# A change to a kernel

A Trainium2 kernel in Tile for eight cores. Each change is traced through the code before it is run; then its result is given, and at the end why.

## The inputs

From the reference program:

~~~python
kernel_name = 'mk_decoder_preln_d1_seqx_r8_ab15ef'
~~~

The reference program's inputs, by name, type and shape, before any split over the cores:

~~~text
x: bfloat16 [64, 64, 256]
ctx_512: bfloat16 [64, 64, 64]
L0_attn_Wq: bfloat16 [16, 256, 16]
L0_attn_bq: bfloat16 [16, 16]
L0_attn_Wk: bfloat16 [4, 256, 16]
L0_attn_bk: bfloat16 [4, 16]
L0_attn_Wv: bfloat16 [4, 256, 16]
L0_attn_bv: bfloat16 [4, 16]
L0_xattn_Wc: bfloat16 [256, 256]
L0_xattn_bc: bfloat16 [256]
L0_ffn_gate_weight: bfloat16 [64, 256]
L0_ffn_Wg: bfloat16 [64, 176, 256]
L0_ffn_Wu: bfloat16 [64, 176, 256]
L0_ffn_Wd: bfloat16 [64, 256, 176]
L0_ffn_Sg: bfloat16 [352, 256]
L0_ffn_Su: bfloat16 [352, 256]
L0_ffn_Sd: bfloat16 [256, 352]
~~~

## The kernel

This version passes the check below.

~~~python
import numpy as np
import ml_dtypes
import concourse.tile as tile
from concourse import bass, mybir
from concourse.libnrt import ArmIdentity, get_fabric
BF = mybir.dt.bfloat16
F32 = mybir.dt.float32
F16 = mybir.dt.float16
I32 = mybir.dt.int32
ALU = mybir.AluOpType
AF = mybir.ActivationFunctionType
AX = mybir.AxisListType
GROUPS = [list(range(8))]
NT = 4
WLOW = 150
SKEW = 12
NEG = -1.0e30
def input_shard_spec():
    c = ("core_a", "core_b", "hbm")
    return {
        "L0_ffn_Wg": (c, None, None),
        "L0_ffn_Wu": (c, None, None),
        "L0_ffn_Wd": (c, None, None),
    }
def enc(u):
    return np.where(u < 2048, u - 2048, u - 2047)
class Blob:
    def __init__(self):
        self.parts = []
        self.at = {}
        self.n = 0
    def add(self, name, arr):
        a = np.zeros((128, arr.shape[1]), np.float32)
        a[: arr.shape[0]] = arr
        self.parts.append(a)
        self.at[name] = (self.n, arr.shape[0], arr.shape[1])
        self.n += arr.shape[1]
    def array(self):
        return np.concatenate(self.parts, axis=1)
def make_blobs():
    p = np.arange(128)
    f0, b0, f1, h1 = Blob(), Blob(), Blob(), Blob()
    f0.add("ident_f", np.eye(128))
    gm = np.zeros((128, 4))
    gm[p, (p % 64) // 16] = 0.25
    f0.add("gmask", gm)
    vm = np.zeros((128, 2))
    vm[p, p // 64] = 1.0
    f0.add("vmask", vm)
    b0.add("idup", (p[:, None] % 64 == p[None, :] % 64).astype(np.float32))
    q = np.arange(64)
    mq = np.where(q[None, :] > q[:, None], NEG, 0.0)
    b0.add("maskq", np.tile(mq, (2, 1)))
    mk = np.where(q[:, None] > q[None, :], NEG, 0.0)
    b0.add("maskk", np.tile(mk, (2, 1)))
    sel = np.zeros((128, 2, 2, 128))
    for half in range(2):
        for m in range(2):
            for pp in range(2):
                for g2 in range(2):
                    sel[64 * half + m * 4 + 2 * pp + g2, m, pp, 64 * g2:64 * g2 + 64] = -1.0
    b0.add("sel", sel.reshape(128, 512))
    r32 = np.arange(32)
    j, e = r32 // 8, r32 % 8
    f1.add("lt", ((e[:, None] == e[None, :]) & (j[:, None] < j[None, :])).astype(np.float32))
    f1.add("ta", (e[:, None] == e[None, :]).astype(np.float32))
    f1.add("e8", (e[:, None] == np.arange(8)[None, :]).astype(np.float32))
    kk = np.arange(96)
    kch, ke = kk // 8, kk % 8
    f1.add("md", (ke[:, None] == np.arange(8)[None, :]).astype(np.float32))
    ma = np.zeros((96, 6))
    ma[kk, ke // 2] = 1.0
    ma[kk, 4 + ke // 4] = 1.0
    f1.add("ma", ma)
    f1.add("d8", np.tile(np.eye(8).reshape(1, 64), (128, 1)))
    sa = np.zeros((96, 2, 8, 128))
    for cl in range(8):
        c = kch * 8 + cl
        for i in range(96):
            if c[i] < 64:
                sa[i, 0, cl, 64 * (ke[i] % 2) + c[i]] = 1.0
            else:
                sa[i, 1, cl, 32 * (ke[i] % 4) + c[i] - 64] = 1.0
    h1.add("sa", sa.reshape(96, 2048))
    for h in range(2):
        ue = np.zeros((128, 8, 4, 4))
        for qq in range(4):
            for jj in range(4):
                n = 512 * (4 * h + jj) + 64 * (2 * qq + p // 64) + p % 64
                ue[:, :, qq, jj] = enc(n)[:, None]
        h1.add("uenc%d" % h, ue.reshape(128, 128))
    return f0, b0, f1, h1
def make_core_tables():
    p = np.arange(128)
    tid = np.zeros((8, 128, 4), np.float32)
    for r in range(8):
        for t in range(4):
            tid[r, :, t] = 512 * (2 * t + p // 64) + 64 * r + p % 64
    it = np.zeros((2, 8, 2, 128), np.float32)
    for h in range(2):
        for r in range(8):
            for t in range(2):
                it[h, r, t] = enc(512 * (4 * h + 2 * t + p // 64) + 64 * r + p % 64)
    return tid, it.reshape(2, 2048).astype(np.float16)
def kernel(tc: tile.TileContext, ins: dict, outs: list) -> None:
    nc = tc.nc
    out = outs[0]
    V, S, P, T, Y = nc.vector, nc.scalar, nc.gpsimd, nc.tensor, nc.sync
    pid = nc.sync.partition_id()
    from contextlib import ExitStack
    with ExitStack() as es:
        cp = es.enter_context(tc.tile_pool(name="cp", bufs=1))
        wk = es.enter_context(tc.tile_pool(name="wk", bufs=4))
        lt = es.enter_context(tc.tile_pool(name="lt", bufs=1))
        dr = es.enter_context(tc.tile_pool(name="dr", bufs=1, space=bass.MemoryType.DRAM))
        psA = es.enter_context(tc.tile_pool(name="psA", bufs=2, space=bass.MemoryType.PSUM))
        psB = es.enter_context(tc.tile_pool(name="psB", bufs=2, space=bass.MemoryType.PSUM))
        psC = es.enter_context(tc.tile_pool(name="psC", bufs=2, space=bass.MemoryType.PSUM))
        rw = es.enter_context(tc.tile_pool(name="rw", bufs=1))
        rx_cm = tc.tile_pool(name="rx", bufs=1)
        rx = rx_cm.__enter__()
        def pb(shape, dt=F32):
            return psB.tile(shape, dt, tag="b", name="pb")
        def pc(shape, dt=F32):
            return psC.tile(shape, dt, tag="c", name="pc")
        def pa(shape, dt=F32):
            return psA.tile(shape, dt, tag="a", name="pa")
        cs = {}
        def blob(name, b, dt, eng):
            npdt = {BF: ml_dtypes.bfloat16, F16: np.float16, F32: np.float32}[dt]
            t = cp.tile([128, b.n], dt, name="c_" + name)
            d = nc.inline_tensor(b.array().astype(npdt), name="k_" + name)
            eng.dma_start(out=t[:], in_=d[:])
            for k, (o, rows, n) in b.at.items():
                cs[k] = t[0:rows, o:o + n]
        f0, b0, f1, h1 = make_blobs()
        wq_b = cp.tile([128, 16, 2, 16], BF, name="wq_b")
        wk_b = cp.tile([128, 4, 2, 16], BF, name="wk_b")
        wv_b = cp.tile([128, 4, 2, 16], BF, name="wv_b")
        xt = cp.tile([128, NT, 256], BF, name="xt")
        cx = rw.tile([128, NT, 2, 64], BF, name="cx")
        cv = rw.tile([128, 8, 64], BF, name="cv")
        xv = ins["x"][:].rearrange("(t c r) s e -> c r s t e", r=8, c=2)
        cxv = ins["ctx_512"][:].rearrange("(t c r) s e -> c r s t e", r=8, c=2)
        cvv = ins["ctx_512"][:].rearrange("(b r) s e -> r s b e", r=8)
        blob("f0", f0, F32, S)
        Y.dma_start(out=xt[0:64, :, :], in_=xv[0, bass.ds(pid, 1)].rearrange("r s t e -> s (r t) e"))
        S.dma_start(out=wk_b[:], in_=ins["L0_attn_Wk"][:].rearrange("h (p k) d -> p h (k d)", k=2))
        Y.dma_start(out=xt[64:128, :, :], in_=xv[1, bass.ds(pid, 1)].rearrange("r s t e -> s (r t) e"))
        S.dma_start(out=wv_b[:], in_=ins["L0_attn_Wv"][:].rearrange("h (p k) d -> p h (k d)", k=2))
        S.dma_start(out=wq_b[:], in_=ins["L0_attn_Wq"][:].rearrange("h (p k) d -> p h (k d)", k=2))
        warm = cp.tile([128, 1], F32, name="warm")
        V.memset(warm[:], 0.0)
        S.activation(warm[:], warm[:], AF.Exp)
        bqk = cp.tile([128, 3], BF, name="bqk")
        bqv = ins["L0_attn_bq"][:].rearrange("(g m i) (d o) -> m i g d o", m=2, i=2, o=1)
        for m in range(2):
            for i in range(2):
                P.dma_start(out=bqk[64 * i:64 * i + 64, m:m + 1], in_=bqv[m, i])
        bkv = ins["L0_attn_bk"][:].rearrange("h (d o) -> (h d) o", o=1)
        for i in range(2):
            P.dma_start(out=bqk[64 * i:64 * i + 64, 2:3], in_=bkv)
        bvr = cp.tile([128, 64], BF, name="bvr")
        Y.dma_start(out=bvr[:], in_=ins["L0_attn_bv"][:].rearrange("(o h) d -> o (h d)", o=1).to_broadcast([128, 64]))
        blob("b0", b0, BF, Y)
        for c in range(2):
            Y.dma_start(out=cx[64 * c:64 * c + 64, :, 0, :], in_=cxv[c, bass.ds(pid, 1)].rearrange("r s t e -> s (r t) e"))
        for h in range(2):
            Y.dma_start(out=cv[64 * h:64 * h + 64, :, :], in_=cvv[bass.ds(pid, 1)].rearrange("r s b e -> s (r b) e"))
        wc_b = rw.tile([128, 2, 256], BF, name="wc_b")
        Y.dma_start(out=wc_b[:], in_=ins["L0_xattn_Wc"][:].rearrange("(a p) i -> p a i", p=128))
        bcr = cp.tile([1, 256], BF, name="bcr")
        Y.dma_start(out=bcr[:], in_=ins["L0_xattn_bc"][:].rearrange("(o h) -> o h", o=1))
        gt_b = cp.tile([64, 256], BF, name="gt_b")
        Y.dma_start(out=gt_b[:], in_=ins["L0_ffn_gate_weight"][:])
        sg_b = rw.tile([88, 2, 4, 256], BF, name="sg_b")
        Y.dma_start(out=sg_b[:, 0], in_=ins["L0_ffn_Sg"][:].rearrange("(a p) i -> p a i", p=88))
        Y.dma_start(out=sg_b[:, 1], in_=ins["L0_ffn_Su"][:].rearrange("(a p) i -> p a i", p=88))
        sd_b = rw.tile([128, 2, 352], BF, name="sd_b")
        Y.dma_start(out=sd_b[:], in_=ins["L0_ffn_Sd"][:].rearrange("(a p) i -> p a i", p=128))
        tidt, itt = make_core_tables()
        tid_d = nc.inline_tensor(tidt, name="k_tid")
        it_d = nc.inline_tensor(itt, name="k_it")
        wg_b = rx.tile([88, 2, 16, 256], BF, name="wg_b")
        wd_b = rx.tile([128, 16, 176], BF, name="wd_b")
        Y.dma_start(out=wg_b[:, 0], in_=ins["L0_ffn_Wg"][:].rearrange("e (a p) i -> p (e a) i", p=88))
        Y.dma_start(out=wg_b[:, 1], in_=ins["L0_ffn_Wu"][:].rearrange("e (a p) i -> p (e a) i", p=88))
        Y.dma_start(out=wd_b[:], in_=ins["L0_ffn_Wd"][:].rearrange("e (a p) i -> p (e a) i", p=128))
        blob("f1", f1, F32, Y)
        blob("h1", h1, F16, Y)
        tid = cp.tile([128, 4], F32, name="tid")
        Y.dma_start(out=tid[:], in_=tid_d[bass.ds(pid, 1), :, :].rearrange("r p t -> (r p) t"))
        it = cp.tile([128, 2048], F16, name="it")
        Y.dma_start(out=it[:], in_=it_d[0:1, :].to_broadcast([128, 2048]))
        idf = cs["ident_f"]
        idb = cp.tile([128, 128], BF, name="idb")
        idh = cp.tile([128, 128], F16, name="idh")
        ones = cp.tile([128, 128], BF, name="ones")
        mhalf = cp.tile([128, 1], F32, name="mhalf")
        V.memset(mhalf[:], -0.5)
        bias = cp.tile([128, 256], BF, name="bias")
        wq = cp.tile([128, 2, 256], BF, name="wq")
        wkv = cp.tile([128, 2, 192], BF, name="wkv")
        bqf = cp.tile([128, 2], F32, name="bqf")
        bkg = cp.tile([128, 4], F32, name="bkg")
        xb = cp.tile([128, NT, 256], F32, name="xb")
        mts = []
        for i in range(4):
            m_ = cp.tile([128, 128], F32, name=f"mt{i}")
            V.memset(m_[:], 0.0)
            mts.append(m_)
        V.memset(ones[:], 1.0)
        V.memset(bias[:], 0.0)
        for k in range(2):
            for dup in range(2):
                V.tensor_copy(wkv[:, k, 64 * dup:64 * dup + 64].rearrange("e (h d) -> e h d", d=16), wk_b[:, :, k, :])
            V.tensor_copy(wkv[:, k, 128:192].rearrange("e (h d) -> e h d", d=16), wv_b[:, :, k, :])
        V.tensor_copy(idb[:], idf)
        V.tensor_copy(idh[:], idf)
        for k in range(2):
            V.tensor_copy(wq[:, k, :].rearrange("e (i g d) -> e i g d", i=4, g=4), wq_b[:].rearrange("e (g i) k d -> e i k g d", i=4)[:, :, k])
        V.tensor_copy(bqf[:], bqk[:, 0:2])
        V.tensor_scalar(out=bkg[:], in0=cs["gmask"], scalar1=bqk[:, 2:3], scalar2=None, op0=ALU.mult)
        vb1 = cp.tile([128, 8, 2, 2, 17], F16, name="vb1")
        vb2 = cp.tile([128, 8, 2, 2, 17], F16, name="vb2")
        for vb in (vb1, vb2):
            P.tensor_copy(vb[:, :, :, :, 16], cs["vmask"].unsqueeze(1).unsqueeze(1).to_broadcast([128, 8, 2, 2]))
        kb2 = cp.tile([128, 8, 4, 64], F16, name="kb2")
        wcT = cp.tile([128, 2, 256], BF, name="wcT")
        gtT = cp.tile([128, 2, 64], F32, name="gtT")
        sgT = cp.tile([128, 2, 2, 352], BF, name="sgT")
        sdT = cp.tile([88, 4, 256], BF, name="sdT")
        def mask_k(dst, src, bk):
            for g in range(4):
                if bk:
                    S.activation(dst[:, :, g, :], src, AF.Identity, scale=cs["gmask"][:, g:g + 1], bias=bkg[:, g:g + 1])
                else:
                    S.activation(dst[:, :, g, :], src, AF.Copy, scale=cs["gmask"][:, g:g + 1])
        def setup_x():
            V.tensor_copy(bias[0:1, :], bcr[:])
        def add_bv(t):
            P.tensor_tensor(out=xb[:, t].rearrange("p (g i d) -> p g i d", g=4, i=4), in0=xt[:, t].rearrange("p (g i d) -> p g i d", g=4, i=4),
                            in1=bvr[:].rearrange("p (g d) -> p g d", g=4).unsqueeze(2).to_broadcast([128, 4, 4, 16]), op=ALU.add)
        def setup_cross():
            for t in range(NT):
                P.tensor_copy(cx[:, t, 1, :], cx[:, t, 0, :])
            for t in range(NT):
                pt = pb([128, 128], BF)
                T.transpose(pt[:], cx[:, t].rearrange("p a d -> p (a d)"), idb[:])
                mask_k(kb2[:, 2 * t:2 * t + 2], pt[:].rearrange("p (c k) -> p c k", c=2), False)
            for b in range(8):
                P.tensor_tensor(out=vb2[:, b, :, :, 0:16], in0=cv[:, b].rearrange("p (a g d) -> p a g d", a=2, g=2),
                                in1=cs["vmask"].unsqueeze(1).unsqueeze(3).to_broadcast([128, 2, 2, 16]), op=ALU.mult)
            for i in range(2):
                pt = pb([128, 256], BF)
                for o in range(2):
                    T.transpose(pt[:, 128 * o:128 * o + 128], wc_b[:, o, 128 * i:128 * i + 128], idb[:])
                S.copy(wcT[:, i, :], pt[:])
        def setup_router():
            pt = pb([128, 2, 64], BF)
            for i in range(2):
                T.transpose(pt[:, i, :], gt_b[:, 128 * i:128 * i + 128], idb[0:64, 0:64])
            S.copy(gtT[:], pt[:])
        def setup_shared():
            for gu in range(2):
                pt = pb([128, 2, 352], BF)
                for i in range(2):
                    for a in range(4):
                        T.transpose(pt[:, i, 88 * a:88 * a + 88], sg_b[:, gu, a, 128 * i:128 * i + 128], idb[0:88, 0:88])
                S.copy(sgT[:, gu], pt[:])
            pt = pb([88, 4, 256], BF)
            for a in range(4):
                for o in range(2):
                    T.transpose(pt[:, a, 128 * o:128 * o + 128], sd_b[:, o, 88 * a:88 * a + 88], idb[:])
            S.mul(sdT[:], pt[:], 0.5)
        mi = [0]
        def attn_core(qT, kb, vb, causal):
            sc = pa([128, 2, 2, 256])
            halves = [slice(64 * h, 64 * h + 64) for h in range(2)]
            if causal:
                for h, r in enumerate(halves):
                    T.matmul(sc[:, h].rearrange("p m (g k) -> p (m g) k", g=4), lhsT=cs["idup"][r, :], rhs=cs["maskq"][r, :].unsqueeze(1).to_broadcast([64, 8, 64]), start=True, stop=False, skip_group_check=True)
            for m in range(2):
                for h, r in enumerate(halves):
                    for c in range(2):
                        T.matmul(sc[64 * c:64 * c + 64, h, m, :], lhsT=qT[r, m, 64 * c:64 * c + 64], rhs=kb[r, c, :, :].rearrange("p g k -> p (g k)"),
                                 start=(not causal and m == 0), stop=True, skip_group_check=True)
            mt = mts[mi[0] % 4]
            mi[0] += 1
            V.tensor_reduce(out=mt[:].rearrange("p (h x) -> p h x", h=2)[:, :, 0:8],
                            in_=sc[:].rearrange("p h m (g k) -> p h (m g) k", g=4), axis=AX.X, op=ALU.max)
            yield
            mp = pb([128, 128])
            T.transpose(mp[:], mt[:], idf)
            mT = wk.tile([128, 128], BF, tag="mT", name="mT")
            S.copy(mT[:], mp[:])
            yield
            st = pa([128, 2, 2, 2, 2, 64])
            if causal:
                for h, r in enumerate(halves):
                    T.matmul(st[:, h].rearrange("p c a m q -> p (c a m) q"), lhsT=cs["idup"][r, :], rhs=cs["maskk"][r, :].unsqueeze(1).to_broadcast([64, 8, 64]), start=True, stop=False, skip_group_check=True)
            for pp in range(2):
                for m in range(2):
                    for h, r in enumerate(halves):
                        T.matmul(st[:, h, :, pp, m, :], lhsT=cs["sel"][r, (m * 2 + pp) * 128:(m * 2 + pp) * 128 + 128],
                                 rhs=mT[r, :].rearrange("p (c q) -> p c q", c=2), start=(not causal and pp == 0 and m == 0), stop=False, skip_group_check=True)
            for c in range(2):
                for pp in range(2):
                    for h, r in enumerate(halves):
                        T.matmul(st[:, h, c, pp], lhsT=kb[r, c, 2 * pp:2 * pp + 2, :].rearrange("p g k -> p (g k)"),
                                 rhs=qT[r, :, 64 * c:64 * c + 64], start=False, stop=True, skip_group_check=True)
            pT = wk.tile([128, 2, 2, 2, 2, 64], F16, tag="pT", name="pT", bufs=3)
            S.activation(pT[:], st[:], AF.Exp)
            yield
            o = pb([128, 2, 2, 2, 2, 17])
            for h in range(2):
                for pp in range(2):
                    for m in range(2):
                        for c in range(2):
                            T.matmul(o[64 * c:64 * c + 64, pp, :, m, h, :], lhsT=pT[:, h, c, pp, m, :],
                                     rhs=vb[:, c, pp].rearrange("p g d -> p (g d)"), start=True, stop=True, skip_group_check=True)
            ov = o[:].rearrange("p a g m h d -> p (a g m h) d")
            rs = wk.tile([128, 16], F32, tag="rs", name="rs")
            V.reciprocal(rs[:], ov[:, :, 16])
            on = wk.tile([128, 256], F32, tag="on", name="on", bufs=2)
            V.tensor_tensor(out=on[:].rearrange("p (h d) -> p h d", d=16), in0=ov[:, :, 0:16], in1=rs[:].unsqueeze(2).to_broadcast([128, 16, 16]), op=ALU.mult)
            return on
        def layernorm(x, out):
            st = wk.tile([128, 6], F32, tag="bst", name="bst")
            V.bn_stats(st[:], x)
            mv = wk.tile([128, 2], F32, tag="bmv", name="bmv")
            V.bn_aggr(mv[:], st[:])
            rstd = wk.tile([128, 1], F32, tag="rstd", name="rstd")
            V.tensor_scalar(out=rstd[:], in0=mv[:, 1:2], scalar1=1e-5, scalar2=None, op0=ALU.add)
            P.tensor_tensor(out=rstd[:], in0=rstd[:], in1=mhalf[:], op=ALU.pow)
            oa_, ia_ = out(x)
            V.tensor_scalar(out=oa_, in0=ia_, scalar1=mv[:, 0:1], scalar2=rstd[:], op0=ALU.subtract, op1=ALU.mult)
        def split(pt):
            hi = wk.tile([128, 2, 128], BF, tag="hi", name="hi")
            S.copy(hi[:], pt[:])
            lo = wk.tile([128, 2, 128], BF, tag="lo", name="lo")
            V.tensor_tensor(out=lo[:], in0=pt[:], in1=hi[:], op=ALU.subtract)
            return hi, lo
        x2 = cp.tile([128, NT, 256], F32, name="x2")
        acs = cp.tile([88, NT, 4, 128], BF, name="acs")
        h3b = cp.tile([128, NT, 256], BF, name="h3b")
        W = cp.tile([128, NT, 64], F32, name="W")
        WT = cp.tile([64, 8, 64], F32, name="WT")
        def attn_tile(t, first=False):
            xn = wk.tile([128, 256], F32, tag="xn", name="xn", bufs=3)
            layernorm(xt[:, t, :], lambda x: (xn[:], x))
            if first:
                setup_x()
            yield
            pt = pb([128, 2, 128])
            for k in range(2):
                T.transpose(pt[:, k, :], xn[:].rearrange("p (f k) -> p k f", k=2)[:, k, :], idf)
            xs = split(pt)
            yield
            add_bv(t)
            pq = pb([128, 512])
            for m in range(3):
                for k in range(2):
                    for x_ in range(2):
                        T.matmul(pq[:, 128 * m:128 * m + 128], lhsT=wq[:, k, 128 * m:128 * m + 128] if m < 2 else wkv[:, k, 0:128], rhs=xs[x_][:, k, :],
                                 start=(m == 0 and k == 0 and x_ == 0), stop=(k == 1 and x_ == 1), skip_group_check=True)
            for c in range(2):
                for k in range(2):
                    for x_ in range(2):
                        for d in range(2):
                            T.matmul(pq[64 * d:64 * d + 64, 384 + 64 * c:448 + 64 * c], lhsT=xs[x_][:, k, 64 * c:64 * c + 64], rhs=wkv[:, k, 128:192],
                                     start=False, stop=(k == 1 and x_ == 1), skip_group_check=True)
            qT = wk.tile([128, 2, 128], F16, tag="qT", name="qT")
            for m in range(2):
                S.activation(qT[:, m, :], pq[:, 128 * m:128 * m + 128], AF.Identity, bias=bqf[:, m:m + 1])
            kb = wk.tile([128, 2, 4, 64], F16, tag="kb", name="kb")
            mask_k(kb, pq[:, 256:384].rearrange("p (c k) -> p c k", c=2), True)
            for c in range(2):
                V.tensor_tensor(out=vb1[:, 2 * t + c, :, :, 0:16], in0=pq[:, 384 + 64 * c:448 + 64 * c].rearrange("p (a g d) -> p a g d", a=2, g=2),
                                in1=cs["vmask"].unsqueeze(1).unsqueeze(3).to_broadcast([128, 2, 2, 16]), op=ALU.mult)
            yield
            on = yield from attn_core(qT, kb, vb1[:, 2 * t:2 * t + 2], True)
            yield
            x1 = wk.tile([128, 256], F32, tag="x1", name="x1")
            P.tensor_tensor(out=x1[:], in0=on[:], in1=xb[:, t, :], op=ALU.add)
            if first:
                setup_cross()
            x2n = wk.tile([128, 256], F16, tag="x2n", name="x2n")
            layernorm(x1[:], lambda x: (x2n[:].rearrange("p (i g d) -> p g i d", i=4, g=4), x.rearrange("p (g i d) -> p g i d", i=4, g=4)))
            yield
            pt = pb([128, 2, 128], F16)
            for m in range(2):
                T.transpose(pt[:, m, :], x2n[:, 128 * m:128 * m + 128], idh[:])
            qT = wk.tile([128, 2, 128], F16, tag="qT", name="qT")
            S.copy(qT[:], pt[:])
            yield
            on = yield from attn_core(qT, kb2[:, 2 * t:2 * t + 2], vb2[:, 2 * t:2 * t + 2], False)
            yield
            pt = pb([128, 2, 128])
            for k in range(2):
                T.transpose(pt[:, k, :], on[:, 128 * k:128 * k + 128], idf)
            os = split(pt)
            yield
            px = pb([128, 256])
            T.matmul(px[:], lhsT=ones[:], rhs=bias[:], start=True, stop=False)
            for k in range(2):
                for x_ in range(2):
                    T.matmul(px[:], lhsT=os[x_][:, k, :], rhs=wcT[:, k, :], start=False, stop=(k == 1 and x_ == 1))
            V.tensor_tensor(out=x2[:, t, :], in0=px[:], in1=x1[:], op=ALU.add)
            yield
            if first:
                setup_router()
                setup_shared()
            h3 = wk.tile([128, 256], F32, tag="xn", name="h3", bufs=3)
            layernorm(x2[:, t, :], lambda x: (h3[:], x))
            P.tensor_copy(h3b[:, t, :], h3[:])
            yield
            pt = pb([128, 2, 128])
            for k in range(2):
                T.transpose(pt[:, k, :], h3[:, 128 * k:128 * k + 128], idf)
            h3T = wk.tile([128, 2, 128], F32, tag="h3T", name="h3T", bufs=3)
            S.copy(h3T[:], pt[:])
            h3Tb = wk.tile([128, 2, 128], BF, tag="h3Tb", name="h3Tb")
            S.copy(h3Tb[:], pt[:])
            yield
            pl = pb([128, 64])
            for k in range(2):
                T.matmul(pl[:], lhsT=h3T[:, k, :], rhs=gtT[:, k, :], start=(k == 0), stop=(k == 1))
            g8 = wk.tile([128, 8], F32, tag="g8", name="g8")
            V.tensor_reduce(out=g8[:], in_=pl[:].rearrange("p (g e) -> p g e", g=8), axis=AX.X, op=ALU.max)
            s8 = wk.tile([128, 8], F32, tag="s8", name="s8")
            V.max(s8[:], g8[:])
            nm = wk.tile([128, 1], F32, tag="nm", name="nm")
            V.tensor_scalar(out=nm[:], in0=s8[:, 0:1], scalar1=-1.0, scalar2=None, op0=ALU.mult)
            ex = wk.tile([128, 64], F32, tag="ex", name="ex")
            sm = wk.tile([128, 1], F32, tag="sm", name="sm")
            S.activation(ex[:], pl[:], AF.Exp, bias=nm[:], accum_out=sm[:])
            gmk = wk.tile([128, 8], F32, tag="gmk", name="gmk")
            V.tensor_scalar(out=gmk[:], in0=g8[:], scalar1=s8[:, 2:3], scalar2=None, op0=ALU.is_ge)
            tm = wk.tile([128, 64], F32, tag="tm", name="tm")
            V.tensor_tensor(out=tm[:].rearrange("p (g e) -> p g e", g=8), in0=ex[:].rearrange("p (g e) -> p g e", g=8),
                            in1=gmk[:].unsqueeze(2).to_broadcast([128, 8, 8]), op=ALU.mult)
            t8 = wk.tile([128, 8], F32, tag="t8", name="t8")
            V.max(t8[:], tm[:])
            rsm = wk.tile([128, 1], F32, tag="rsm", name="rsm")
            V.reciprocal(rsm[:], sm[:])
            w0 = wk.tile([128, 64], F32, tag="w0", name="w0")
            V.scalar_tensor_tensor(out=w0[:], in0=tm[:], scalar=t8[:, 5:6], in1=tm[:], op0=ALU.is_ge, op1=ALU.mult)
            V.tensor_scalar(out=W[:, t, :], in0=w0[:], scalar1=rsm[:], scalar2=None, op0=ALU.mult)
            yield
            pt = pb([64, 128])
            T.transpose(pt[:], W[:, t, :], idf)
            S.copy(WT[:, 2 * t:2 * t + 2, :], pt[:].rearrange("e (c s) -> e c s", c=2))
            yield
            pg, pu = pb([88, 4, 128]), pb([88, 4, 128])
            for gu, dst in ((0, pg), (1, pu)):
                for a in range(4):
                    for k in range(2):
                        T.matmul(dst[:, a, :], lhsT=sgT[:, gu, k, 88 * a:88 * a + 88], rhs=h3Tb[:, k, :], start=(k == 0), stop=(k == 1), skip_group_check=True)
            th = wk.tile([88, 4, 128], F32, tag="th", name="th", bufs=2)
            S.activation(th[:], pg[:], AF.Tanh, scale=0.5)
            V.scalar_tensor_tensor(out=th[:], in0=th[:], scalar=1.0, in1=pg[:], op0=ALU.add, op1=ALU.mult)
            V.tensor_tensor(out=acs[:, t], in0=th[:], in1=pu[:], op=ALU.mult)
        hbuf = dr.tile([4096, 256], BF, name="hbuf")
        wxs = [cp.tile([32, 8, 64], F32, name="wx%d" % h) for h in range(2)]
        def exchange(h):
            with tc.collective(replica_groups=GROUPS, shared_outs=[wxs[h][:]], sems=1) as cc:
                n = 0
                for jl in range(4):
                    n += cc.remote_dma_broadcast_einops(wxs[h][8 * jl:8 * jl + 8], WT[:, 4 * h + jl, :], remote_sem=cc.sems[0], rearrange="R (S e) s -> S e R s")
                cc.wait_inc(cc.sems[0], n, acquire=[wxs[h][:]])
            hv = hbuf[2048 * h:2048 * h + 2048, :]
            hj = hv.rearrange("(j r s) f -> j r s f", j=4, r=8)
            with tc.collective(replica_groups=GROUPS, shared_outs=[hv], sems=1) as cc:
                n = 0
                for jl in range(4):
                    c, t = jl % 2, 2 * h + jl // 2
                    n += cc.remote_dma_broadcast_einops(hj[jl], h3b[64 * c:64 * c + 64, t, :], remote_sem=cc.sems[0], repeat="R p f -> S R p f")
                cc.wait_inc(cc.sems[0], n, acquire=[hv])
        Ms, cums, rcs, pos_ = [], [], [], []
        st8 = cp.tile([32, 4], F32, name="st8")
        def positions(h):
            wxf = wxs[h][:].rearrange("p r s -> p (r s)")
            M = cp.tile([32, 512], F16, name="M%d" % h)
            rc = cp.tile([32, 1], F32, name="rc%d" % h)
            V.tensor_scalar(out=M[:], in0=wxf, scalar1=0.0, scalar2=0.0, op0=ALU.is_gt, op1=ALU.add, accum_out=rc[:])
            po = pb([32, 2])
            T.matmul(po[:, 0:1], lhsT=cs["lt"], rhs=rc[:], start=True, stop=(h == 0), skip_group_check=True)
            T.matmul(po[:, 1:2], lhsT=cs["ta"], rhs=rc[:], start=False, stop=(h == 0), skip_group_check=True)
            if h:
                T.matmul(po[:, 0:1], lhsT=cs["ta"], rhs=rcs[0][:], start=False, stop=True, skip_group_check=True)
                T.matmul(po[:, 1:2], lhsT=cs["ta"], rhs=rcs[0][:], start=False, stop=True, skip_group_check=True)
            bt = cp.tile([32, 2], F32, name="bt%d" % h)
            V.tensor_copy(bt[:], po[:])
            cum = cp.tile([32, 512], F32, name="cum%d" % h)
            V.tensor_tensor_scan(out=cum[:], data0=M[:], data1=M[:], initial=bt[:, 0:1], op0=ALU.add, op1=ALU.max)
            junk = wk.tile([32, 512], F32, tag="junk", name="junk", bufs=1)
            V.tensor_scalar(out=junk[:], in0=cum[:], scalar1=95.0, scalar2=0.0, op0=ALU.is_lt, op1=ALU.add, accum_out=st8[:, h:h + 1])
            junk = wk.tile([32, 512], F32, tag="junk", name="junk", bufs=1)
            V.tensor_scalar(out=junk[:], in0=cum[:], scalar1=bt[:, 1:2], scalar2=0.0, op0=ALU.is_lt, op1=ALU.add, accum_out=st8[:, 2 + h:3 + h])
            Ms.append(M)
            cums.append(cum)
            rcs.append(rc)
            pos_.append(bt)
        wgT = cp.tile([128, 8, 2, 2, 176], BF, name="wgT")
        wdT = cp.tile([88, 8, 2, 256], BF, name="wdT")
        def weights():
            for e in range(8):
                with tc.high_priority(offset=-WLOW):
                    pt = pc([128, 2, 2, 176], BF)
                    for gu in range(2):
                        for k in range(2):
                            for a in range(2):
                                T.transpose(pt[:, gu, k, 88 * a:88 * a + 88], wg_b[:, gu, 2 * e + a, 128 * k:128 * k + 128], idb[0:88, 0:88])
                    V.tensor_copy(wgT[:, e], pt[:])
                yield
                with tc.high_priority(offset=-WLOW):
                    pt = pc([88, 2, 256], BF)
                    for a in range(2):
                        for o in range(2):
                            T.transpose(pt[:, a, 128 * o:128 * o + 128], wd_b[:, 2 * e + o, 88 * a:88 * a + 88], idb[:])
                    S.mul(wdT[:, e], pt[:], 0.5)
                yield
        def silu(dst, pg, shape, tag):
            th = wk.tile(shape, F32, tag=tag, name=tag, bufs=2)
            S.activation(th[:], pg[:, 0], AF.Tanh, scale=0.5)
            V.scalar_tensor_tensor(out=th[:], in0=th[:], scalar=1.0, in1=pg[:, 0], op0=ALU.add, op1=ALU.mult)
            V.tensor_tensor(out=dst, in0=th[:], in1=pg[:, 1], op=ALU.mult)
        I16 = mybir.dt.int16
        def experts(h):
            wxf = wxs[h][:].rearrange("p r s -> p (r s)")
            sl = lt.tile([32, 512], F32, name="sl")
            V.scalar_tensor_tensor(out=sl[:], in0=cums[h][:], scalar=95.0, in1=Ms[h][:], op0=ALU.is_le, op1=ALU.mult)
            wm = lt.tile([32, 512], F32, name="wm")
            V.tensor_tensor(out=wm[:], in0=sl[:], in1=wxf, op=ALU.mult)
            V.tensor_tensor(out=sl[:], in0=sl[:], in1=cums[h][:], op=ALU.mult)
            ptt = pc([128, 2, 4, 32])
            for q in range(4):
                T.transpose(ptt[:, 0, q, :], sl[:, 128 * q:128 * q + 128], idf[0:32, 0:32])
                T.transpose(ptt[:, 1, q, :], wm[:, 128 * q:128 * q + 128], idf[0:32, 0:32])
            yield
            perm = [ptt[:, i].rearrange("p q (j e) -> p q j e", e=8) for i in range(2)]
            def eqj(t):
                return t.rearrange("p (e q j) -> p q j e", e=8, q=4)
            s1 = lt.tile([128, 128], F32, name="s1")
            V.tensor_copy(eqj(s1[:]), perm[0])
            w16 = lt.tile([128, 128], F16, name="w16")
            S.copy(eqj(w16[:]), perm[1])
            ch = lt.tile([128, 128], I16, name="ch")
            V.tensor_scalar(out=ch[:], in0=s1[:], scalar1=0.125, scalar2=-0.5625, op0=ALU.mult, op1=ALU.add)
            cl = lt.tile([128, 128], F16, name="cl")
            V.scalar_tensor_tensor(out=cl[:], in0=ch[:], scalar=-8.0, in1=s1[:], op0=ALU.mult, op1=ALU.add)
            oa = lt.tile([128, 12, 128], F16, name="oa")
            for c in range(12):
                V.tensor_scalar(out=oa[:, c, :], in0=ch[:], scalar1=float(c), scalar2=None, op0=ALU.is_equal)
            ob = lt.tile([128, 8, 128], F16, name="ob")
            for c in range(8):
                V.tensor_scalar(out=ob[:, c, :], in0=cl[:], scalar1=float(c + 1), scalar2=None, op0=ALU.is_equal)
            bv = lt.tile([128, 2, 8, 128], F16, name="bv")
            V.tensor_tensor(out=bv[:, 0], in0=ob[:], in1=cs["uenc%d" % h].unsqueeze(1).to_broadcast([128, 8, 128]), op=ALU.mult)
            V.tensor_tensor(out=bv[:, 1], in0=ob[:], in1=w16[:].unsqueeze(1).to_broadcast([128, 8, 128]), op=ALU.mult)
            yield
            plist = pc([96, 16, 8])
            oav = oa[:].rearrange("p c (e x) -> p (c e) x", e=8)
            bvv = bv[:].rearrange("p v c (e x) -> p (v c e) x", e=8)
            for i in range(16):
                T.matmul(plist[:].rearrange("p x e -> p (x e)"), lhsT=oav[:, :, i], rhs=bvv[:, :, i], start=(i == 0), stop=(i == 15))
            dl = lt.tile([96, 16, 8], F32, name="dl")
            V.tensor_tensor(out=dl[:], in0=plist[:], in1=cs["md"].unsqueeze(1).to_broadcast([96, 16, 8]), op=ALU.mult)
            dv = lt.tile([96, 16], F32, name="dv")
            V.tensor_reduce(out=dv[:], in_=dl[:], axis=AX.X, op=ALU.add)
            da = lt.tile([96, 6, 16], F16, name="da")
            V.tensor_tensor(out=da[:], in0=dv[:].unsqueeze(1).to_broadcast([96, 6, 16]), in1=cs["ma"].unsqueeze(2).to_broadcast([96, 6, 16]), op=ALU.mult)
            yield
            plo = pc([128, 6, 2])
            dav = da[:].rearrange("p a (v l) -> p a v l", v=2)
            sav = cs["sa"].rearrange("p (b l x) -> p b l x", b=2, l=8)
            for part, a0, a1 in ((0, 0, 4), (1, 4, 6)):
                for l in range(8):
                    T.matmul(plo[:, a0:a1, :], lhsT=sav[:, part, l, :], rhs=dav[:, a0:a1, :, l], start=(l == 0 and part == 0), stop=(l == 7), skip_group_check=True)
            tk = lt.tile([128, 6, 2], F32, name="tk")
            V.tensor_copy(tk[:], plo[:])
            ige = lt.tile([128, 6], F32, name="ige")
            V.tensor_scalar(out=ige[:], in0=tk[:, :, 0], scalar1=0.0, scalar2=None, op0=ALU.is_ge)
            idx = lt.tile([128, 6], I32, name="idx")
            V.scalar_tensor_tensor(out=idx[:], in0=tk[:, :, 0], scalar=2048.0, in1=ige[:], op0=ALU.add, op1=ALU.subtract)
            xe = lt.tile([128, 2, 8, 96], BF, name="xe")
            for a in range(6):
                gt = wk.tile([128, 256], BF, tag="gt", name="gt", bufs=6)
                P.indirect_dma_start(out=gt[:], out_offset=None, in_=hbuf[0:2048 * (h + 1), :], in_offset=bass.IndirectOffsetOnAxis(ap=idx[:, a:a + 1], axis=0))
                yield
                pt = pc([128, 2, 128], BF)
                for k in range(2):
                    T.transpose(pt[:, k, :], gt[:, 128 * k:128 * k + 128], idb[:])
                if a < 4:
                    V.tensor_copy(xe[:, :, 2 * a:2 * a + 2, 0:64], pt[:].rearrange("p k (e c) -> p k e c", e=2))
                else:
                    V.tensor_copy(xe[:, :, 4 * (a - 4):4 * (a - 4) + 4, 64:96], pt[:].rearrange("p k (e c) -> p k e c", e=4))
            ae = lt.tile([88, 8, 2, 96], BF, name="ae")
            for e in range(8):
                yield
                pg = pc([88, 2, 2, 96])
                for gu in range(2):
                    for a in range(2):
                        for k in range(2):
                            T.matmul(pg[:, gu, a, :], lhsT=wgT[:, e, gu, k, 88 * a:88 * a + 88], rhs=xe[:, k, e, :], start=(k == 0), stop=(k == 1), skip_group_check=True)
                silu(ae[:, e], pg, [88, 2, 96], "the")
            oe = lt.tile([128, 6, 256], BF, name="oe")
            for a in range(6):
                yield
                px = pc([128, 256])
                n_e, w0_, w1_, sz = (2, 0, 64, 64) if a < 4 else (4, 64, 96, 32)
                e0 = 2 * a if a < 4 else 4 * (a - 4)
                for i in range(n_e):
                    for m in range(2):
                        T.matmul(px[sz * i:sz * i + sz, :], lhsT=ae[:, e0 + i, m, w0_:w1_], rhs=wdT[:, e0 + i, m, :], start=(m == 0), stop=(m == 1), skip_group_check=True)
                S.copy(oe[:, a, :], px[:])
            for g in range(4):
                yield
                py = pa([128, 4, 256])
                for a in range(6):
                    oh = wk.tile([128, 512], F16, tag="oh", name="oh", bufs=8)
                    V.tensor_scalar(out=oh[:], in0=it[:, 512 * g:512 * g + 512], scalar1=tk[:, a, 0:1], scalar2=tk[:, a, 1:2], op0=ALU.is_equal, op1=ALU.mult)
                    for i in range(4):
                        T.matmul(py[:, i, :], lhsT=oh[:, 128 * i:128 * i + 128], rhs=oe[:, a, :],
                                 start=(a == 0 and i % 2 == 0), stop=(a == 5), skip_group_check=True)
                S.copy(ys[h][:, 2 * g:2 * g + 2, :].rearrange("p r x -> p (r x)"), py[:].rearrange("p a f -> p (a f)"))
        def run(gens):
            live = list(gens)
            while live:
                for g in list(live):
                    try:
                        next(g)
                    except StopIteration:
                        live.remove(g)
        def after(n, g):
            for _ in range(n):
                yield
            yield from g
        def first_half():
            a, b = attn_tile(0, first=True), attn_tile(1)
            live = [a, b]
            while live:
                for g in list(live):
                    try:
                        next(g)
                    except StopIteration:
                        live.remove(g)
                yield
        ys, yrs, rs_, la_ = [], [], [], []
        ones32 = cp.tile([32, 128], F32, name="ones32")
        P.memset(ones32[:], 1.0)
        fli = cp.tile([1, 1], I32, name="fli")
        def late_buffers():
            rx_cm.__exit__(None, None, None)
            la = es.enter_context(tc.tile_pool(name="la", bufs=1, reuse_waits="tile"))
            la_.append(la)
            ys.extend([la.tile([128, 8, 512], BF, name="y%d" % h) for h in range(2)])
            yrs.extend([cp.tile([128, 8, 512], BF, name="yr0"), la.tile([128, 8, 512], BF, name="yr1")])
            P.memset(ys[1][:], 0.0)
            res = dr.tile([8, NT, 128, 256], BF, name="res")
            rs_.append(res)
            for r in range(0, 8, 4):
                Y.dma_start(out=res[r:r + 4].rearrange("r t p f -> p (r t) f"), in_=ys[1][:].rearrange("p r (t f) -> p (r t) f", t=2))
        def half_a():
            yield from first_half()
            exchange(0)
            yield
            positions(0)
            flag_a()
            yield
            late_buffers()
            yield from experts(0)
        def flag_a():
            fl = cp.tile([32, 1], F32, name="fl")
            V.tensor_scalar(out=fl[:], in0=pos_[0][:, 1:2], scalar1=95.0, scalar2=None, op0=ALU.is_lt)
            pf = pb([1, 1])
            T.matmul(pf[:], lhsT=fl[:], rhs=ones32[:, 0:1], start=True, stop=True)
            V.tensor_copy(fli[:], pf[:])
        run([half_a(), after(SKEW, attn_tile(2)), after(SKEW, attn_tile(3)), after(5, weights())])
        exchange(1)
        positions(1)
        p8 = pb([8, 4])
        T.matmul(p8[:, 0:1], lhsT=cs["e8"], rhs=rcs[1][:], start=True, stop=True, skip_group_check=True)
        T.matmul(p8[:, 1:3], lhsT=cs["e8"], rhs=st8[:, 2:4], start=False, stop=True, skip_group_check=True)
        l8 = cp.tile([8, 4], F32, name="l8")
        V.tensor_copy(l8[:, 0:3], p8[:, 0:3])
        V.tensor_scalar(out=l8[:, 0:1], in0=l8[:, 0:1], scalar1=0.0, scalar2=None, op0=ALU.is_gt)
        V.scalar_tensor_tensor(out=l8[:, 3:4], in0=l8[:, 2:3], scalar=2048.0, in1=l8[:, 1:2], op0=ALU.add, op1=ALU.subtract)
        i95 = cp.tile([8, 1], I32, name="i95")
        V.scalar_tensor_tensor(out=i95[:], in0=l8[:, 3:4], scalar=l8[:, 0:1], in1=l8[:, 1:2], op0=ALU.mult, op1=ALU.add)
        g95 = cp.tile([8, 256], BF, name="g95")
        P.indirect_dma_start(out=g95[:], out_offset=None, in_=hbuf[:, :], in_offset=bass.IndirectOffsetOnAxis(ap=i95[:, 0:1], axis=0))
        c95 = cp.tile([32, 2, 8], F32, name="c95")
        for h in range(2):
            V.tensor_scalar(out=c95[:, h, :], in0=cs["e8"], scalar1=st8[:, h:h + 1], scalar2=None, op0=ALU.mult)
        pth = pb([128, 8])
        for h in range(2):
            T.matmul(pth[:], lhsT=ones32[:], rhs=c95[:, h, :], start=(h == 0), stop=(h == 1))
        thr = cp.tile([128, 8], F32, name="thr")
        V.tensor_copy(thr[:], pth[:])
        thra = cp.tile([128, 8, 8], F32, name="thra")
        with tc.collective(replica_groups=GROUPS, shared_outs=[thra[:]], sems=1) as cc:
            n = cc.remote_dma_broadcast_einops(thra[:], thr[:], remote_sem=cc.sems[0], repeat="R p f -> S p R f")
            cc.wait_inc(cc.sems[0], n, acquire=[thra[:]])
        def send(h):
            with tc.collective(replica_groups=GROUPS, shared_outs=[yrs[h][:]], sems=1) as cc:
                n = cc.remote_dma_broadcast_einops(yrs[h][:], ys[h][:], remote_sem=cc.sems[0], rearrange="R p S f -> S p R f")
                cc.wait_inc(cc.sems[0], n, acquire=[yrs[h][:]])
        send(0)
        x95 = cp.tile([128, 2, 8], BF, name="x95")
        pt = pb([128, 2, 8], BF)
        for k in range(2):
            T.transpose(pt[:, k, :], g95[:, 128 * k:128 * k + 128], idb[0:8, 0:8])
        V.tensor_copy(x95[:], pt[:])
        pg = pb([88, 2, 2, 8])
        for e in range(8):
            for gu in range(2):
                for a in range(2):
                    for k in range(2):
                        T.matmul(pg[:, gu, a, e:e + 1], lhsT=wgT[:, e, gu, k, 88 * a:88 * a + 88], rhs=x95[:, k, e:e + 1], start=(k == 0 and e == 0 and gu == 0 and a == 0), stop=(k == 1), skip_group_check=True)
        a95 = cp.tile([88, 2, 8], F32, name="a95")
        silu(a95[:], pg, [88, 2, 8], "th95")
        ad = cp.tile([88, 2, 8, 8], BF, name="ad")
        V.tensor_tensor(out=ad[:], in0=a95[:].unsqueeze(3).to_broadcast([88, 2, 8, 8]),
                        in1=cs["d8"][0:88].rearrange("p (a b) -> p a b", a=8).unsqueeze(1).to_broadcast([88, 2, 8, 8]), op=ALU.mult)
        px = pb([8, 256])
        for e in range(8):
            for m in range(2):
                T.matmul(px[:], lhsT=ad[:, m, e, :], rhs=wdT[:, e, m, :], start=(e == 0 and m == 0), stop=(e == 7 and m == 1))
        oe95 = cp.tile([8, 256], BF, name="oe95")
        S.copy(oe95[:], px[:])
        o95 = cp.tile([64, 256], BF, name="o95")
        with tc.collective(replica_groups=GROUPS, shared_outs=[o95[:]], sems=1) as cc:
            n = cc.remote_dma_broadcast_einops(o95[:], oe95[:], remote_sem=cc.sems[0], repeat="R p f -> S (R p) f")
            cc.wait_inc(cc.sems[0], n, acquire=[o95[:]])
        flag = nc.values_load(fli[0:1, 0:1], min_val=0, max_val=32)
        with tc.If(flag > 0):
            Y.dma_start(out=it[:], in_=it_d[1:2, :].to_broadcast([128, 2048]))
            run([experts(1)])
        send(1)
        wov = cp.tile([128, NT, 64], F32, name="wov")
        pw = pb([64, 512])
        for t in range(NT):
            V.scalar_tensor_tensor(out=wov[:, t, :], in0=thra[:].rearrange("p r e -> p (r e)"), scalar=tid[:, t:t + 1],
                                   in1=W[:, t, :], op0=ALU.is_lt, op1=ALU.mult)
            T.transpose(pw[:, 128 * t:128 * t + 128], wov[:, t, :], idf)
        wovT = cp.tile([64, 512], F16, name="wovT")
        S.copy(wovT[:], pw[:])
        py = pa([128, NT, 256])
        for t in range(NT):
            for a in range(4):
                T.matmul(py[:, t, :], lhsT=acs[:, t, a, :], rhs=sdT[:, a, :], start=(a == 0 and t % 2 == 0), stop=False, skip_group_check=True)
        for h in range(2):
            for r in range(8):
                T.matmul(py[:, 2 * h:2 * h + 2, :].rearrange("p t f -> p (t f)"), lhsT=idb[:], rhs=yrs[h][:, r, :], start=False, stop=False, skip_group_check=True)
        for t in range(NT):
            T.matmul(py[:, t, :], lhsT=wovT[:, 128 * t:128 * t + 128], rhs=o95[:], start=False, stop=True, skip_group_check=True)
        fo = la_[0].tile([128, NT, 256], BF, name="fo")
        for t in range(NT):
            V.tensor_tensor(out=fo[:, t, :], in0=py[:, t, :], in1=x2[:, t, :], op=ALU.add)
        res = rs_[0]
        place = {ArmIdentity(k, n=128).logical: ArmIdentity(k, n=128).pa for k in range(128)}
        def mask(a, b):
            return get_fabric().get_dma_mask(a.rid, int(a.se_id), b.rid, int(b.se_id))
        with tc.collective(replica_groups=GROUPS, shared_outs=[res[:]], sems=1) as cc:
            for arm in tc.SwitchCoreId([mybir.EngineType.Pool], n=128):
                lr = arm.logical % 8
                b0_ = arm.logical - lr
                dst = place[b0_]
                cc.remote_dma(res[lr].rearrange("t p f -> p t f"), fo[:], remote_sem=cc.sems[0],
                              pid=dst.pnc, routing_id=dst.rid, dma_engine_mask=mask(arm.pa, dst))
                if lr == 0:
                    tot = sum(bin(mask(place[b0_ + k], dst)).count("1") for k in range(8))
                    cc.wait_inc(cc.sems[0], tot, acquire=[res[:]])
        ov = out[:].rearrange("(t c r) s e -> t r c (s e)", r=8, c=2)
        rv = res[:].rearrange("r t (c s) f -> t r c (s f)", c=2)
        for t in range(NT):
            (Y if t % 2 else S).dma_start(out=ov[t], in_=rv[t])
~~~

## The check

Each version is built for the chip and then run in the instruction-level simulator with its race detector on. The run must end, and the outputs must be finite and agree with the reference within bounds. A version can fail by a data race, a semaphore race, a deadlock, NaN or inf, wrong values, a read of memory that it has not written, or a refusal by the build. The simulator fills memory that was never written with NaN and refuses most reads of bytes that still belong to an earlier tile. Tile gives a tile its slot at its first write; tiles of one tag take their slots in the order in which the code first writes them, while other ready work may be reordered; a deadlock over slots is found when the kernel is built.

## Change 1, to the kernel above

~~~diff
--- before.py
+++ after.py
@@ -13,7 +13,7 @@
 GROUPS = [list(range(8))]
 NT = 4
 WLOW = 150
-SKEW = 12
+SKEW = 6
 NEG = -1.0e30
 def input_shard_spec():
     c = ("core_a", "core_b", "hbm")
@@ -309,7 +309,7 @@
                     for h, r in enumerate(halves):
                         T.matmul(st[:, h, c, pp], lhsT=kb[r, c, 2 * pp:2 * pp + 2, :].rearrange("p g k -> p (g k)"),
                                  rhs=qT[r, :, 64 * c:64 * c + 64], start=False, stop=True, skip_group_check=True)
-            pT = wk.tile([128, 2, 2, 2, 2, 64], F16, tag="pT", name="pT", bufs=3)
+            pT = wk.tile([128, 2, 2, 2, 2, 64], F16, tag="pT", name="pT")
             S.activation(pT[:], st[:], AF.Exp)
             yield
             o = pb([128, 2, 2, 2, 2, 17])
@@ -322,7 +322,7 @@
             ov = o[:].rearrange("p a g m h d -> p (a g m h) d")
             rs = wk.tile([128, 16], F32, tag="rs", name="rs")
             V.reciprocal(rs[:], ov[:, :, 16])
-            on = wk.tile([128, 256], F32, tag="on", name="on", bufs=2)
+            on = wk.tile([128, 256], F32, tag="on", name="on")
             V.tensor_tensor(out=on[:].rearrange("p (h d) -> p h d", d=16), in0=ov[:, :, 0:16], in1=rs[:].unsqueeze(2).to_broadcast([128, 16, 16]), op=ALU.mult)
             return on
         def layernorm(x, out):
@@ -347,7 +347,7 @@
         W = cp.tile([128, NT, 64], F32, name="W")
         WT = cp.tile([64, 8, 64], F32, name="WT")
         def attn_tile(t, first=False):
-            xn = wk.tile([128, 256], F32, tag="xn", name="xn", bufs=3)
+            xn = wk.tile([128, 256], F32, tag="xn", name="xn", bufs=4)
             layernorm(xt[:, t, :], lambda x: (xn[:], x))
             if first:
                 setup_x()
@@ -411,14 +411,14 @@
             if first:
                 setup_router()
                 setup_shared()
-            h3 = wk.tile([128, 256], F32, tag="xn", name="h3", bufs=3)
+            h3 = wk.tile([128, 256], F32, tag="xn", name="h3", bufs=4)
             layernorm(x2[:, t, :], lambda x: (h3[:], x))
             P.tensor_copy(h3b[:, t, :], h3[:])
             yield
             pt = pb([128, 2, 128])
             for k in range(2):
                 T.transpose(pt[:, k, :], h3[:, 128 * k:128 * k + 128], idf)
-            h3T = wk.tile([128, 2, 128], F32, tag="h3T", name="h3T", bufs=3)
+            h3T = wk.tile([128, 2, 128], F32, tag="h3T", name="h3T", bufs=4)
             S.copy(h3T[:], pt[:])
             h3Tb = wk.tile([128, 2, 128], BF, tag="h3Tb", name="h3Tb")
             S.copy(h3Tb[:], pt[:])
@@ -457,7 +457,7 @@
                 for a in range(4):
                     for k in range(2):
                         T.matmul(dst[:, a, :], lhsT=sgT[:, gu, k, 88 * a:88 * a + 88], rhs=h3Tb[:, k, :], start=(k == 0), stop=(k == 1), skip_group_check=True)
-            th = wk.tile([88, 4, 128], F32, tag="th", name="th", bufs=2)
+            th = wk.tile([88, 4, 128], F32, tag="th", name="th", bufs=3)
             S.activation(th[:], pg[:], AF.Tanh, scale=0.5)
             V.scalar_tensor_tensor(out=th[:], in0=th[:], scalar=1.0, in1=pg[:], op0=ALU.add, op1=ALU.mult)
             V.tensor_tensor(out=acs[:, t], in0=th[:], in1=pu[:], op=ALU.mult)
@@ -550,13 +550,13 @@
             V.tensor_scalar(out=ch[:], in0=s1[:], scalar1=0.125, scalar2=-0.5625, op0=ALU.mult, op1=ALU.add)
             cl = lt.tile([128, 128], F16, name="cl")
             V.scalar_tensor_tensor(out=cl[:], in0=ch[:], scalar=-8.0, in1=s1[:], op0=ALU.mult, op1=ALU.add)
-            oa = lt.tile([128, 12, 128], F16, name="oa")
+            oa = lt.tile([128, 12, 128], F16, tag="m0", name="oa")
             for c in range(12):
                 V.tensor_scalar(out=oa[:, c, :], in0=ch[:], scalar1=float(c), scalar2=None, op0=ALU.is_equal)
-            ob = lt.tile([128, 8, 128], F16, name="ob")
+            ob = lt.tile([128, 8, 128], F16, tag="m2", name="ob")
             for c in range(8):
                 V.tensor_scalar(out=ob[:, c, :], in0=cl[:], scalar1=float(c + 1), scalar2=None, op0=ALU.is_equal)
-            bv = lt.tile([128, 2, 8, 128], F16, name="bv")
+            bv = lt.tile([128, 2, 8, 128], F16, tag="m1", name="bv")
             V.tensor_tensor(out=bv[:, 0], in0=ob[:], in1=cs["uenc%d" % h].unsqueeze(1).to_broadcast([128, 8, 128]), op=ALU.mult)
             V.tensor_tensor(out=bv[:, 1], in0=ob[:], in1=w16[:].unsqueeze(1).to_broadcast([128, 8, 128]), op=ALU.mult)
             yield
@@ -584,7 +584,7 @@
             V.tensor_scalar(out=ige[:], in0=tk[:, :, 0], scalar1=0.0, scalar2=None, op0=ALU.is_ge)
             idx = lt.tile([128, 6], I32, name="idx")
             V.scalar_tensor_tensor(out=idx[:], in0=tk[:, :, 0], scalar=2048.0, in1=ige[:], op0=ALU.add, op1=ALU.subtract)
-            xe = lt.tile([128, 2, 8, 96], BF, name="xe")
+            xe = lt.tile([128, 2, 8, 96], BF, tag="m0", name="xe")
             for a in range(6):
                 gt = wk.tile([128, 256], BF, tag="gt", name="gt", bufs=6)
                 P.indirect_dma_start(out=gt[:], out_offset=None, in_=hbuf[0:2048 * (h + 1), :], in_offset=bass.IndirectOffsetOnAxis(ap=idx[:, a:a + 1], axis=0))
@@ -596,7 +596,7 @@
                     V.tensor_copy(xe[:, :, 2 * a:2 * a + 2, 0:64], pt[:].rearrange("p k (e c) -> p k e c", e=2))
                 else:
                     V.tensor_copy(xe[:, :, 4 * (a - 4):4 * (a - 4) + 4, 64:96], pt[:].rearrange("p k (e c) -> p k e c", e=4))
-            ae = lt.tile([88, 8, 2, 96], BF, name="ae")
+            ae = lt.tile([88, 8, 2, 96], BF, tag="m1", name="ae")
             for e in range(8):
                 yield
                 pg = pc([88, 2, 2, 96])
@@ -605,7 +605,7 @@
                         for k in range(2):
                             T.matmul(pg[:, gu, a, :], lhsT=wgT[:, e, gu, k, 88 * a:88 * a + 88], rhs=xe[:, k, e, :], start=(k == 0), stop=(k == 1), skip_group_check=True)
                 silu(ae[:, e], pg, [88, 2, 96], "the")
-            oe = lt.tile([128, 6, 256], BF, name="oe")
+            oe = lt.tile([128, 6, 256], BF, tag="m2", name="oe")
             for a in range(6):
                 yield
                 px = pc([128, 256])
~~~

### Trace

1. The hunks in order.
- `SKEW = 12` becomes 6: the generators of tiles 2 and 3 start six rounds earlier.
- `pT` goes from 3 to 4 slots (the pool default).
- `on` goes from 2 to 4 slots.
- Tag `xn` (tiles xn and h3) goes from 3 to 4, both call sites alike.
- `h3T` goes from 3 to 4, and `th` from 2 to 3.
- `oa` and `xe` share lt tag m0, `bv` and `ae` share m1, `ob` and `oe` share m2. The lt pool has bufs=1.
- No shape, index, matmul flag or semaphore is edited.

2. The round table for SKEW. The sections of `attn_tile`, cut at yields, are:
- s0 xn; s1 transpose and split; s2 pq, qT, kb, vb1
- s3 sc; s4 mT; s5 st, pT; s6 o, on
- s7 x1, x2n; s8 the second qT
- s9 to s12 the second core
- s13 split; s14 x2; s15 h3; s16 h3T; s17 router; s18 WT; s19 pg, pu.

Tiles 0 and 1 run section r in round r. With `after(SKEW, ...)`, tiles 2 and 3 run section r-6. Tiles 0 and 1 end in round 19 and tiles 2 and 3 in round 25. `exchange(0)` is issued in round 20, `positions(0)` in 21, and `late_buffers()` plus the start of `experts(0)` in 22.

3. Does an earlier start read a setup product before its write? `setup_x` is in round 0. `setup_cross` writes all of kb2 and wcT and columns 0:16 of vb2 in tile 0's s7, round 7; tile 2 first reads kb2 in s9, round 15. `setup_router` and `setup_shared` run in round 15; tile 2 reads gtT in round 23 and sgT in round 25. vb1's ones column, the bias and the mask blobs are written before any generator runs. Every write precedes its read in the traced order, so the dependencies exist.

4. Live counts per wk tag at SKEW 6, four slots each unless noted.
- mT (s4 to s5): round 10 has tiles 0 and 1 (second core) and 2 and 3 (first core), four live, consumed in round 11. Four fit.
- pT (s5 to s6): four are written in round 11 and read in round 12. Four slots hold them; the old three would have been tight.
- on (s6 to s7, s12 to s13): four in round 12, four slots.
- qT (s2 to s5, s8 to s11): round 8 writes four, held to round 11. The earlier pair ended in round 5.
- kb: two in round 2 and two in round 8.
- x1 (s7 to s14): tiles 0 and 1 in rounds 7 to 14, tiles 2 and 3 in 13 to 20. Four are live in rounds 13 and 14.
- hi/lo: pairs in rounds 1, 7, 13, 19, each dead one round later.
- xn/h3: pairs in rounds 0, 6, 15, 21.
- h3Tb (s16 to s19): two in 16 to 19, two in 22 to 25.

No tag demands a slot whose last reader is traced later than the new first write. No slot cycle arises.

5. PSUM slots. psA holds two tiles of 4096 bytes, two banks each; psB and psC hold two one-bank tiles each: 4+2+2 = 8 banks, unchanged. Is any psA or psB tile held across a yield? `sc` is reduced before its yield, `st` is read by the Exp before its yield, and `o` by the multiply before the return; `pq`, `pt`, `px` and `pl` likewise. In s19 `pg, pu` may hold two slots of tag b together; nothing is first written between them, and the same tile's `pt` of s18 is freed by its S.copy, which depends on neither. In round 25 tile 2's pair precedes tile 3's, and tile 3's waits only on tile 2's silu. Closed.

6. The mt ring is four persistent tiles chosen by `mts[mi[0] % 4]`. Round 3: tiles 0, 1 take mt0, mt1. Round 9, in list order: tiles 0, 1 take mt2, mt3, then tiles 2, 3 take mt0, mt1. Round 15: tiles 2, 3 take mt2, mt3. Each mt is read in the round after its write, so mt0 of round 3 is transposed in round 4, long before round 9. Columns outside 0:8 of each half stay zero from the memset. No value is overwritten early.

7. Exchange against the moved tiles. `exchange(0)` reads `WT[:, 4 * h + jl, :]`, indices 0 to 3, and h3b tiles 0 and 1. Tile 2 writes h3b[:,2] in round 21 and WT[:,4:6] in round 24: disjoint and still traced after round 20. `exchange(1)` comes after `run`, so it sees tiles 2 and 3 finished in the trace.

8. Does `rx_cm.__exit__` move ahead of readers of wg_b and wd_b? `weights()` starts in round 5 and has 16 sections, the last in round 20. `late_buffers` is in round 22. Neither depends on SKEW. The pc order also stays: weights first, experts afterwards.

9. m0: `oa` is 12·128·2 = 3072 bytes, `xe` 2·8·96·2 = 3072. The last reader of oa is `lhsT=oav[:, :, i]` at i=15. The first write of xe is the V copy after the first gather, whose `idx` comes from plo, da, dv and plist, hence after that matmul. The wait on oa's release is thus met without needing xe. xe is fully written: a 0 to 3 fill columns 0:64 of pairs e=2a,2a+1; a 4 and 5 fill 64:96.

10. m1: `bv` 4096 bytes, `ae` 3072 on 88 partitions. bv's last reader is the same plist matmul; ae is first written by silu for e=0, after xe. The matmul on ae reads only its 88 partitions, each e written by its own silu.

11. m2: `ob` 2048 bytes, `oe` 3072. ob's last readers are the two multiplies into bv; oe is first written after ae. Rows: 2·64 or 4·32 = 128, so each px and oe slice is complete.

12. The second use, `experts(1)` inside the If: oa(1) takes m0 from xe(0), whose readers are the h=0 pg matmuls; bv(1) takes m1 from ae(0), read by the h=0 px matmuls; ob(1) takes m2 from oe(0), read by the h=0 py matmuls. All are traced before the If. Inside the block oa(1) to xe(1) rotates as in step 9. `tk` has its own tag and survives to the `oh` loop.

13. Space, in bytes per partition. Growth in wk: pT 1·2048, on 2·1024, xn 1024, h3T 1024, th 2048: 8192. In lt, before: 3072+2048+4096+3·3072 = 18432; after: 3072+4096+3072 = 10240; saved 8192. The net is 0, and every size is a multiple of 32. Both pools lie below rx and la, whose base is unmoved.

14. Operand legality: no engine, dtype or shape changes; GpSimd gets no PSUM operand, which the Trainium skill's PSUM page forbids. Sums keep their order, so values do not move.

15. Weighing: no fault was met. The riskiest new access is xe's first write into oa's bytes; it is closed by `idx` depending on the plist matmuls that end oa's life. The remaining doubt is an unseen builder limit on slots. Forecast: the version should pass.

Verdict before the run: it passes the check (chance of passing: 92 in 100).

### Result

The version passed the check.

## Why change 1 passed

A near version deadlocked:

~~~text
concourse.bass_interp.DeadlockException: Deadlock detected!
Tile pb_938 (needed by I-939, InstMatmult from kernel.py::401) is waiting for a slot of tag 'b' of pool 'psB' (bufs=2); all of that tag's slots are held by pb_890, pb_911.
Tile on_909 (needed by I-910, InstTensorTensor from kernel.py::326) is waiting for a slot of tag 'on' (without tag= or offset=, a tile's tag is its name) of pool 'wk' (bufs=2); all of that tag's slots are held by on_867, on_888.
If the tiles on a line above must be live at the same time, raise bufs= for their tag or give some of them another tag.
[cut]
~~~

From that version to this one (the hunks that bear on the fault; 9 others are left out):

~~~diff
--- before.py
+++ after.py
@@ -323,5 +323,5 @@
             rs = wk.tile([128, 16], F32, tag="rs", name="rs")
             V.reciprocal(rs[:], ov[:, :, 16])
-            on = wk.tile([128, 256], F32, tag="on", name="on", bufs=2)
+            on = wk.tile([128, 256], F32, tag="on", name="on")
             V.tensor_tensor(out=on[:].rearrange("p (h d) -> p h d", d=16), in0=ov[:, :, 0:16], in1=rs[:].unsqueeze(2).to_broadcast([128, 16, 16]), op=ALU.mult)
             return on
~~~

The place most easily broken is round 12. With `SKEW = 6`, tiles 0 and 1 write the second core's `on` there while tiles 2 and 3 write the first core's: four `on` tiles, all read only in the next section. `on = wk.tile([128, 256], F32, tag="on", name="on")` takes the pool's `bufs=4`, so every o tile in psB can be drained and freed.

The near version kept `bufs=2` with the same `SKEW`. Its message gives the two waits. `on_909` waits because `on_867` and `on_888`, by the traced order likely those of tiles 0 and 1, hold both slots. Their next readers are transposes, the first of them into `pb_938`, but psB is full with `pb_890` and `pb_911`, likely the o tiles of tiles 2 and 3. Those are freed only by the multiplies that write `on`, so the two tags wait on each other.

In the earlier passing kernel, `SKEW = 12` kept at most two `on` tiles live: tiles 2 and 3 wrote theirs in rounds 18 and 24, tiles 0 and 1 in 6 and 12.

The deciding rule is the checker's slot rule: a slot is taken at first write, in code order per tag, and freed by the last accessor, here a reader. The message shows it at work. Such a build gives no program.

On a chip. No chip run of this version is shown, and a pass in the simulator leaves that open.

The trace in hindsight. The forecast was right. Step 4 decided it: "on (s6 to s7, s12 to s13): four in round 12, four slots" is the count that the near version, with two slots, fails. Step 5 adds that an o tile is released by the multiply, the other half of the cycle, though the trace did not join the two tags. The round table, live counts, bytes and the 8192 given and saved all recount. One clause of step 3 is false: it has the bias written before any generator runs, but row 0 of `bias` is written by `setup_x` inside tile 0's generator, in round 0; its first read is in round 14, so the step's conclusion stands. Step 13's placement of the pools, "below rx and la, whose base is unmoved", rested on unprinted allocator behaviour, and the pass settles that space sufficed. It also settles step 15's doubt about a builder limit on slots.

To carry over. When a skew between interleaved generators shrinks, recount for each tag the tiles live in the round where two phases meet, and check whether the reader that frees a short tag needs a PSUM slot held by a tile waiting for that same tag.
